# A change to a kernel

A Trainium2 kernel in raw Bass. Each change is traced through the code before it is run; then its result is given, and at the end why.

## The inputs

The reference program's inputs, by name, type and shape:

~~~text
x: float32 [2048, 256]
adj: float32 [2048, 2048]
L0_gnn_W_neigh: float32 [256, 256]
L0_gnn_b_neigh: float32 [256]
L0_gnn_W_self: float32 [256, 256]
L0_gnn_b_self: float32 [256]
L0_ffn_Wg: float32 [256, 8]
L0_ffn_bg: float32 [8]
L0_ffn_W1: float32 [8, 256, 1024]
L0_ffn_b1: float32 [8, 1024]
L0_ffn_W2: float32 [8, 1024, 256]
L0_ffn_b2: float32 [8, 256]
~~~

## The kernel

This version passes the check below. Parts that the changes do not touch are left out, as marked.

~~~python
from contextlib import ExitStack
import concourse.bass as bass
from concourse import mybir
F32 = mybir.dt.float32
F32R = mybir.dt.float32r
BF16 = mybir.dt.bfloat16
I32 = mybir.dt.int32
U32 = mybir.dt.uint32
ALU = mybir.AluOpType
ACT = mybir.ActivationFunctionType
AX = mybir.AxisListType
Rows = bass.IndirectOffsetOnAxis
P = 128
EPS = 1e-5
TOPK = 2
SLOT = 2 * P
NOWHERE = float(1 << 20)
def gnn_moe_kernel(nc, x, adj_t, wn_t, ws_t, b_neigh, b_self, wg, bg, w12, b1_t, b2, out):
    N, D = x.shape
    E, F = b1_t.shape[0], b1_t.shape[1] * b1_t.shape[2]
    T = N // P
    DC = D // P
    FC = F // P
    G1 = D + 2
    HALF = N // 2
    WW = DC * F + FC * D
    WCH = WW // 4
    MAIN = 2 * SLOT
    FIXED = E * (MAIN // SLOT)
    EARLY = 2
    SEEN = T - 6
    FIRST_SLOTS = [(h, e) for h in range(MAIN // SLOT) for e in range(EARLY)]
    MORE = (N + SLOT - MAIN) // P
    OVER = max(min(e * MORE, (TOPK * N + EARLY * SLOT - e * MAIN + e * (P - 1)) // P) for e in range(1, E + 1))
    TURNS = (OVER + 1) // 2
    SOON = 3
    NS = 2 * TURNS + 2
    RING = 4
    RW = D + 4
    TOKEN, DROP, FIRST = D, D + 1, D + 2
    assert T % RING == 0 and T >= 3 * RING and DC == 2 and FC % 2 == 0 and WCH == F
    CAP = N + SLOT + MAIN
    rows = nc.dram_tensor("rows", (E * CAP, RW), F32, kind="Internal").ap()
    with ExitStack() as ctx:
        def sb(name, shape, dt=F32):
            return ctx.enter_context(nc.sbuf_tensor(name, shape, dt))
        def sem(name):
            return ctx.enter_context(nc.semaphore(name))
        def sems(name, n=2):
            return [sem(f"{name}{j}") for j in range(n)]
        ident = sb("ident", [P, P])
        upper = sb("upper", [P, P], BF16)
        wa = sb("wa", [P, 2, WW // 2], F32R)
        ones = sb("ones", [P, P], BF16)
        iota_e = sb("iota_e", [P, E])
        tokens = sb("tokens", [P, T])
        row_no = sb("row_no", [P, MAIN // P])
        wg_sb = sb("wg_sb", [P, DC, E])
        bg_sb = sb("bg_sb", [P, E])
        bias_n = sb("bias_n", [P, D])
        bias_s = sb("bias_s", [P, D])
        bias = sb("bias", [P, D])
        x_sb = sb("x_sb", [P, T, D])
        self_sb = sb("self_sb", [P, T, D])
        stats = sb("stats", [P, T, 6])
        mv = sb("mv", [P, T, 2])
        ln = sb("ln", [P, 4, T])
        hn = sb("hn", [P, 2, D])
        adj_raw = sb("adj_raw", [P, 2, N])
        split = sb("split", [P, max(4 * WW, T * (G1 + D) + 4 * N)], F32R)
        zt = sb("zt", [P, 4 * D], F32R)
        x1 = sb("x1", [P, 2, D])
        xt = sb("xt", [P, D])
        zr = sb("zr", [P, RING, RW])
        ztf = sb("ztf", [P, D])
        sm = sb("sm", [P, 16])
        lg = sb("lg", [P, E])
        top = sb("top", [P, 2, 8])
        top_i = sb("top_i", [P, 2, 8], U32)
        hot = sb("hot", [P, TOPK, E])
        hot_pos = sb("hot_pos", [P, TOPK, E])
        mask = sb("mask", [P, 2, E], BF16)
# ... lines 83 to 91 left out
        more = sb("more", [P, E, MORE])
# ... lines 93 to 130 left out
        def adj_split(b, part):
            at = T * (G1 + D) + (2 * b + part) * N
            return split[:, at:at + N]
        def w_half(v, part, layer):
            if v == 0 and layer == 0:
                return wa[:, part, :]
            at = T * (G1 + D) + part * (WW // 2) if v == 0 else (2 * part + layer) * (WW // 2)
            return split[:, at:at + WW // 2]
        def w_chunk(v, part, c):
            return w_half(v, part, c // 2)[:, c % 2 * WCH:c % 2 * WCH + WCH]
        gw_raw = y_c[:].rearrange("p b j d -> p (b j d)").rearrange("p (c f) -> p c f", c=DC)
        gw_hi = h_hi[:, 0:FC // 2, :].rearrange("p a t -> p (a t)").rearrange("p (c f) -> p c f", c=DC)
        gw_lo = h_hi[:, FC // 2:FC, :].rearrange("p a t -> p (a t)").rearrange("p (c f) -> p c f", c=DC)
        both = ctx.enter_context(nc.psum_tensor("both", [P, 2, 512], F32))
        bank = [both[:, j, :] for j in range(2)] + [ctx.enter_context(nc.psum_tensor(f"bank{j}", [P, 512], F32)) for j in range(2, 8)]
        x_in = sems("x_in", 4)
        gw_in, bias_in = sem("gw_in"), sem("bias_in")
        consts = sem("consts")
        ones_ready = sem("ones_ready")
        dve_own = sem("dve_own")
        var_all, std_all = sem("var_all"), sem("std_all")
        gw_split = sem("gw_split")
        hn_ready, ht_ps, ht_hi, ht_lo = sem("hn_ready"), sem("ht_ps"), sem("ht_hi"), sem("ht_lo")
        gs_ps, g_hi_ready, g_done = sem("gs_ps"), sem("g_hi_ready"), sem("g_done")
        adj_in = sems("adj_in")
        adj_hi, adj_lo = sem("adj_hi"), sem("adj_lo")
        acc_done, acc_read = sem("acc_done"), sem("acc_read")
        var_ready, std_ready, z_ready = sem("var_ready"), sem("std_ready"), sem("z_ready")
        x1_out = sems("x1_out")
        zt_r_ps, zt_r_sb, logit_ps = sem("zt_r_ps"), sem("zt_r_sb"), sem("logit_ps")
        mask_ready, rank_ps, slot_ready = sem("mask_ready"), sem("rank_ps"), sem("slot_ready")
        route = sem("route")
        hot_used = sem("hot_used")
        tail_ready = sem("tail_ready")
        row_out = [sems(f"row_out{r}_") for r in range(RING)]
        table_own = sem("table_own")
# ... lines 167 to 178 left out
        passed = {e: sem(f"passed_{e}") for e in ("sp", "pool", "dve")}
        NQ = FC // 2
        RELUS = [2 + 6 * (q // 2) + 4 * (q % 2) for q in range(NQ)]
        CHOICE = 4
        LN2 = 8
        def chunked(ap, n):
            return ap if n == SLOT else ap.rearrange("p (c t) -> p c t", t=SLOT)[:, :, 0:n]
        def hidden_bank(s, q):
            return bank[2] if isinstance(s, int) and s == 0 and q == NQ - 1 else bank[2 + q]
        def settle(eng, name):
            eng.sem_inc(passed[name], 1)
        def turns_of(eng):
            eng.wait_ge(table_ready, 1)
            return eng.value_load(turns_i[0:1, 0:1], min_val=0, max_val=TURNS)
        def each_turn(eng, turns, turn):
            with eng.Fori(0, SOON) as k:
                with eng.If(k < turns):
                    turn(k)
            with eng.If(turns > SOON):
                with eng.Fori(SOON, TURNS) as k:
                    with eng.If(k < turns):
                        turn(k)
        with nc.Block() as block:
            @block.sync
            def _(sp):
                x_v = x.rearrange("(t p) d -> p t d", p=P)
                for j in range(4):
                    sp.dma_start(x_sb[:, 4 * j:4 * j + 4, :], x_v[:, 4 * j:4 * j + 4, :]).then_inc(x_in[j], 16)
                sp.dma_start(gw_raw[:, :, 0:D], wn_t.rearrange("(c p) f -> p c f", p=P)).then_inc(gw_in, 16)
                sp.dma_start(gw_raw[:, :, D:2 * D], ws_t.rearrange("(c p) f -> p c f", p=P)).then_inc(gw_in, 16)
                sp.dma_start(bias_n[:], b_neigh[None, :].to_broadcast([P, D])).then_inc(bias_in, 16)
                sp.dma_start(bias_s[:], b_self[None, :].to_broadcast([P, D])).then_inc(bias_in, 16)
                sp.dma_start(wg_sb[:], wg.rearrange("(c p) e -> p c e", p=P)).then_inc(bias_in, 16)
                sp.dma_start(bg_sb[:], bg[None, :].to_broadcast([P, E])).then_inc(bias_in, 16)
                for b in range(2):
                    sp.dma_start(adj_raw[:, b, :], adj_t[b]).then_inc(adj_in[b], 16)
                for c in range(4):
                    sp.dma_start(w_raw[:, c * WCH:c * WCH + WCH], w12[0][:, c * WCH:c * WCH + WCH]).then_inc(w_in[c], 16)
                for e in range(EARLY):
                    sp.dma_start(b1_sb[:, e, :], b1_t[e]).then_inc(b_in[e], 16)
                    sp.dma_start(b2_sb[:, e, :], b2[e:e + 1, :].to_broadcast([P, D])).then_inc(b_in[e], 16)
                sp.wait_ge(consts, 1)
                for e in range(EARLY):
                    sp.dma_start(rows[e * CAP:e * CAP + MAIN, :].rearrange("(j p) w -> p j w", p=P),
                                 zeros[:, None, :].to_broadcast([P, MAIN // P, RW])).then_inc(first_fill, 16)
                for b in range(2):
                    sp.wait_ge(adj_lo, 2 * b + 2)
                    sp.dma_start(adj_raw[:, b, :], adj_t[2 + b]).then_inc(adj_in[b], 16)
                def store(i, b):
                    sp.wait_ge(z_ready, i + 1)
                    sp.dma_start(out[bass.ds(i * P, P), :], x1[:, b, :]).then_inc(x1_out[b], 16)
                with sp.Fori(0, T // 2 - 2) as k:
                    for b in range(2):
                        store(2 * k + b, b)
                        sp.wait_ge(adj_lo, 4 * k + 2 * b + 6)
                        sp.dma_start(adj_raw[:, b, :], adj_t[bass.ds(2 * k + b + 4, 1)].rearrange("a p n -> (a p) n")).then_inc(adj_in[b], 16)
                def load_rows(b, at, n=SLOT):
                    sp.dma_start(zg[:, b, 0:n // P, :], rows[bass.ds(at, n), :].rearrange("(j p) w -> p j w", p=P)).then_inc(row_in[b], 16)
                def fill_after(e):
                    at = sp.value_load(fill_at[0:1, e:e + 1], min_val=0, max_val=E * CAP - MAIN)
                    sp.dma_start(rows[bass.ds(at, MAIN), :].rearrange("(j p) w -> p j w", p=P),
                                 zeros[:, None, :].to_broadcast([P, MAIN // P, RW])).then_inc(fill_out, 16)
                def load_weights(c, v, e):
                    hold(w_lo_ready, 4 * v - 3 + c)
                    cols = slice(c * WCH, c * WCH + WCH)
                    sp.dma_start(w_raw[:, cols], w12[bass.ds(e, 1)].rearrange("a p n -> (a p) n")[:, cols]).then_inc(w_in[c], 16)
                def load_biases(v, e):
                    sp.dma_start(b1_sb[:, v, :], b1_t[bass.ds(e, 1)].rearrange("a p n -> (a p) n")).then_inc(b_in[v], 16)
                    sp.dma_start(b2_sb[:, v, :], b2[bass.ds(e, 1), :].to_broadcast([P, D])).then_inc(b_in[v], 16)
                def first_row(u):
                    return sp.value_load(tab[0:1, 1, bass.ds(u, 1)], min_val=0, max_val=E * CAP - SLOT)
                def expert(u):
                    return sp.value_load(tab[0:1, 0, bass.ds(u, 1)], min_val=0, max_val=E - 1)
                def hold(s, value):
                    sp.wait_ge(s, value)
                    settle(sp, "sp")
                def rows_free(s):
                    hold(zt_ps, s + 1)
                    hold(kept_ready, s + 1)
                    hold(coef_step, 3 * s + 3)
                def main_rows(s):
                    h, e = FIRST_SLOTS[s] if s < len(FIRST_SLOTS) else (s % 2, s // 2)
                    load_rows(s % 2, e * CAP + h * SLOT)
# ... lines 262 to 352 left out
            def _(pool):
# ... lines 354 to 373 left out
                pool.iota(row_no[:], [[P, MAIN // P]], base=0, channel_multiplier=1, allow_small_or_imprecise_dtypes=True)
                pool.iota(tokens[:], [[P, T]], base=0, channel_multiplier=1, allow_small_or_imprecise_dtypes=True).then_inc(consts, 1)
                pool.wait_ge(consts, 1)
                pool.affine_select(ident[:], ident[:], [[-1, P]], ALU.not_equal, 1.0, base=0, channel_multiplier=1)
# ... lines 378 to 381 left out
                def scatter(i, r, k):
                    pool.wait_ge(tail_ready, i + 1)
                    pool.wait_ge(slot_ready, i + 1)
                    settle(pool, "pool")
                    for c in range(TOPK):
                        pool.indirect_dma_start(rows, Rows(slot_i[:, r, c:c + 1], 0), zr[:, r, :],
                                                None).then_inc(row_out[r][c], 16)
# ... lines 389 to 393 left out
                def keep(b, n, limit):
                    m = limit.shape[-1]
                    pool.wait_ge(row_in[b], 16 * n)
                    pool.tensor_tensor(kept[:, b, None, 0:m], zg[:, b, None, 0:m, TOKEN].bitcast(I32), limit,
                                       ALU.add).then_inc(kept_ready, 1)
                def add(s, b, n, limit, m=2):
                    for j in range(2):
                        pool.wait_ge(y_added[j], 16 * (s if j < m else FIXED))
                    keep(1 - b, n, limit)
                    pool.wait_ge(kept_ready, s + 1)
                    pool.wait_ge(y_ready, 2 * s + 2)
                    settle(pool, "pool")
                    for j in range(m):
                        pool.indirect_dma_start(out, Rows(kept[:, b, j:j + 1], 0), y_c[:, b, j, :], None,
                                                bounds_check=N - 1, oob_is_err=False,
                                                compute_op=ALU.add).then_inc(y_added[j], 16)
                pool.wait_ge(past_ready, 1)
                keep(0, 1, past[:, 0:1, :])
                for s in range(FIXED):
                    if s == FIXED - 1:
                        turns = turns_of(pool)
                    add(s, s % 2, (s + 1) // 2 + 1, past[:, s + 1:s + 2, :] if s < FIXED - 1 else past_u[:, 0:1, :])
                def turn(k):
                    for b in range(2):
                        u = 2 * k + b
                        add(u + FIXED, b, k + b + FIXED // 2 + 1, past_u[:, bass.ds(u + 1, 1), :], 1)
                each_turn(pool, turns, turn)
            @block.scalar
            def _(act):
                act.wait_ge(ones_ready, 1)
                act.activation(warm[:, 0:1], ones[:, 0:1], ACT.Sqrt)
                act.wait_ge(gw_in, 32)
                act.activation(gw_hi[:], gw_raw[:], ACT.Copy).then_inc(gw_split, 1)
                act.wait_ge(var_all, 1)
                act.activation(ln[:, 1, :], ln[:, 0, :], ACT.Sqrt).then_inc(std_all, 1)
                def rows_high(i, b):
                    act.wait_ge(ht_ps, i + 1)
                    act.activation(zt[:, 2 * D * b:2 * D * b + D], bank[b][:, 0:D], ACT.Copy).then_inc(ht_hi, 1)
                def features_high(i, b):
                    act.wait_ge(gs_ps, i + 1)
                    act.activation(g_hi[:, bass.ds(i, 1), 0:D], bank[2 + b][:, None, 0:D], ACT.Copy).then_inc(g_hi_ready, 1)
                def high(i, b, half, k):
                    act.wait_ge(adj_in[b], 16 * k + 16)
                    cols = slice(half * HALF, half * HALF + HALF)
                    act.activation(adj_split(b, 0)[:, cols], adj_raw[:, b, cols], ACT.Copy).then_inc(adj_hi, 1)
                rows_high(0, 0)
                with act.Fori(0, T // 2 - 1) as k:
                    for b in range(2):
                        rows_high(2 * k + b + 1, 1 - b)
                        features_high(2 * k + b, b)
                rows_high(T - 1, 1)
                for half, i in enumerate((T - 2, T - 1)):
                    high(0, 0, half, 0)
                    features_high(i, i % 2)
                def root(i):
                    act.wait_ge(var_ready, i + 1)
                    act.activation(sm[:, 4:5], mv[:, 0, 1:2], ACT.Sqrt, bias=eps[:]).then_inc(std_ready, 1)
                def logits_in(i):
                    act.wait_ge(zt_r_ps, i + 1)
                    act.activation(ztf[:], bank[6][:, 0:D], ACT.Copy).then_inc(zt_r_sb, 1)
                def tail(i, r, k):
                    b = r % 2
                    act.wait_ge(mask_ready, i + 1)
                    for c in range(TOPK):
                        act.wait_ge(row_out[r][c], 16 * k)
                    act.activation(zr[:, r, TOKEN:TOKEN + 1].bitcast(I32), tokens[:, bass.ds(i, 1)], ACT.Copy)
                    act.activation(zr[:, r, FIRST:FIRST + 1], top_i[:, b, 0:1], ACT.Copy)
                    act.activation(zr[:, r, DROP:DROP + 1], top[:, b, 0:1], ACT.Identity, scale=-1.0,
                                   bias=top[:, b, 1:2]).then_inc(tail_ready, 1)
                for half in range(2):
                    high(1, 1, half, 0)
                for i in range(2):
# ... lines 466 to 470 left out
                    root(i)
                def turn(i, r, k, tailed=True):
                    act.wait_ge(acc_done, i + 1)
                    high(i + 2, r % 2, 0, 2 * k + r // 2 + 1)
                    logits_in(i - 1)
                    high(i + 2, r % 2, 1, 2 * k + r // 2 + 1)
                    root(i)
                    if tailed:
                        tail(i - 2, (r + 2) % RING, k if r >= 2 else k - 1)
# ... lines 480 to 486 left out
                def high_w(v, c, n):
                    act.wait_ge(w_in[c], 16 * n)
                    act.activation(w_chunk(v, 0, c), w_raw[:, c * WCH:c * WCH + WCH], ACT.Copy).then_inc(w_hi_ready, 1)
                def high_z(s, n):
                    act.wait_ge(zt_ps, s + 1)
                    act.activation(chunked(zt[:, 0:2 * D], n), chunked(bank[6][:], n), ACT.Copy).then_inc(zt_hi_ready, 1)
                def drop(s, b, rows_n, n):
                    act.wait_ge(row_in[b], 16 * rows_n)
                    if not isinstance(s, int) or s >= 1:
                        act.wait_ge(coef_step, 3 * s)
                    act.activation(ex[:, 0:n // P], zg[:, b, 0:n // P, DROP], ACT.Exp).then_inc(ex_ready, 1)
                def relu(s, q, v, n):
                    act.wait_ge(hid_ps, NQ * s + q + 1)
                    if not isinstance(s, int) or s > 0 or q >= 2:
                        act.wait_ge(hid_lo, NQ * s + q - 1)
                    for c in range(2):
                        source = hidden_bank(s, q)[:, c * SLOT:c * SLOT + n]
                        bias = b1_sb[:, v, 2 * q + c:2 * q + c + 1]
                        act.activation(h_raw[:, q % 2, c * SLOT:c * SLOT + n], source, ACT.Relu, bias=bias).then_inc(hid_relu, 1)
                        if q % 2:
                            act.activation(h_hi[:, 2 * q + c, 0:n], source, ACT.Relu, bias=bias).then_inc(hid_relu, 1)
                def slot(s, b, v, rows_n, biases_n, chunks, weights_n, n=SLOT):
                    drop(s, b, rows_n, n)
# ... lines 510 to 523 left out
                def results(s, b, m):
                    act.wait_ge(y_biased, s + 1)
                    act.wait_ge(coef_step, 3 * s + 3)
                    if not isinstance(s, int) or s >= 2:
                        act.wait_ge(y_added[0], 16 * s - 16)
                        act.wait_ge(y_added[1], 16 * s - 16 if m == 2 else 16 * FIXED)
                    for j in range(m):
                        act.activation(y_c[:, b, j, :], y_b[:, j * D:j * D + D], ACT.Copy,
                                       scale=coef[:, b, j:j + 1]).then_inc(y_ready, 2 // m)
                def pair(k):
                    for v in range(2):
                        for h in range(2):
                            slot(4 * k + 2 * v + h, h, v, 2 * k + v + 1, k + 1, (2 * h, 2 * h + 1), 2 * k + v + 2)
# ... lines 537 to 568 left out
                    pair(k)
                results(FIXED - 1, 1, 2)
                turns = turns_of(act)
                def turn(k):
                    for b in range(2):
                        slot(2 * k + b + FIXED, b, b, k + FIXED // 2 + 1, k + E // 2 + 1, (0, 1, 2, 3), 2 * k + b + E + 2, P)
                    results(2 * k + FIXED + 1, 1, 1)
                each_turn(act, turns, turn)
            @block.vector
            def _(dve):
                own = [0]
                def link(ins):
                    own[0] += 1
                    ins.then_inc(dve_own, 1)
                    dve.wait_ge(dve_own, own[0])
                for j in range(4):
                    dve.wait_ge(x_in[j], 16)
                    for t in range(4 * j, 4 * j + 4):
                        last = dve.bn_stats(stats[:, t, :], x_sb[:, t, :])
                    if j > 0:
                        for t in range(4 * j - 4, 4 * j):
                            dve.bn_aggr(mv[:, t, :], stats[:, t, :])
                    link(last)
                for t in range(T - 4, T):
                    last = dve.bn_aggr(mv[:, t, :], stats[:, t, :])
                link(last)
                dve.tensor_scalar(ln[:, 0, :], mv[:, :, 1], EPS, None, ALU.add).then_inc(var_all, 1)
                dve.wait_ge(std_all, 1)
                link(dve.reciprocal(ln[:, 1, :], ln[:, 1, :]))
                link(dve.tensor_tensor(ln[:, 2, :], ln[:, 0, :], ln[:, 1, :], ALU.mult))
                link(dve.tensor_tensor(ln[:, 2, :], ln[:, 2, :], ln[:, 1, :], ALU.mult))
                link(dve.tensor_scalar(ln[:, 2, :], ln[:, 2, :], -0.5, 1.5, ALU.mult, ALU.add))
                link(dve.tensor_tensor(ln[:, 3, :], ln[:, 1, :], ln[:, 2, :], ALU.mult))
                def normed(i, b):
                    dve.tensor_scalar(hn[:, b, None, :], x_sb[:, bass.ds(i, 1), :], mv[:, bass.ds(i, 1), 0], ln[:, 3, bass.ds(i, 1)],
                                      ALU.subtract, ALU.mult).then_inc(hn_ready, 1)
                normed(0, 0)
                normed(1, 1)
                dve.wait_ge(gw_split, 1)
                dve.tensor_tensor(gw_lo[:], gw_raw[:], gw_hi[:], ALU.subtract).then_inc(gw_split, 1)
                dve.wait_ge(bias_in, 64)
                link(dve.tensor_tensor(bias[:], bias_n[:], bias_s[:], ALU.add))
                def rows_low(i, b, more=True):
                    dve.wait_ge(ht_hi, i + 1)
                    dve.tensor_tensor(zt[:, 2 * D * b + D:2 * D * b + 2 * D], bank[b][:, 0:D], zt[:, 2 * D * b:2 * D * b + D],
                                      ALU.subtract).then_inc(ht_lo, 1)
                    if more:
                        normed(i + 2, b)
                def features(i, b):
                    dve.wait_ge(g_hi_ready, i + 1)
                    dve.tensor_tensor(g_lo[:, bass.ds(i, 1), :], bank[2 + b][:, None, 0:D], g_hi[:, bass.ds(i, 1), 0:D],
                                      ALU.subtract)
                    dve.tensor_tensor(self_sb[:, bass.ds(i, 1), :], bank[2 + b][:, None, D:2 * D], bias[:, None, :],
                                      ALU.add).then_inc(g_done, 1)
                def low(i, b, half, k):
                    dve.wait_ge(adj_hi, 2 * i + half + 1)
                    cols = slice(half * HALF, half * HALF + HALF)
                    dve.tensor_tensor(adj_split(b, 1)[:, cols], adj_raw[:, b, cols], adj_split(b, 0)[:, cols],
                                      ALU.subtract).then_inc(adj_lo, 1)
                rows_low(0, 0)
                with dve.Fori(0, T // 2 - 2) as k:
                    for b in range(2):
                        rows_low(2 * k + b + 1, 1 - b)
                        features(2 * k + b, b)
                for i in range(T - 4, T):
                    if i + 1 < T:
                        rows_low(i + 1, (i + 1) % 2, more=i + 3 < T)
                    features(i, i % 2)
                    if i == T - 2:
                        low(0, 0, 0, 0)
                first = own[0]
                low(0, 0, 1, 0)
                for half in range(2):
                    low(1, 1, half, 0)
                dve.wait_ge(g_done, T)
                dve.wait_ge(consts, 2)
                def pick(i, b, step):
                    if step > 0:
                        dve.wait_ge(route, CHOICE * i + step)
                    if step == 0:
                        dve.wait_ge(logit_ps, i + 1)
                        dve.tensor_tensor(lg[:], bank[7][:, 0:E], bg_sb[:], ALU.add).then_inc(route, 1)
                    if step == 1:
                        if not isinstance(i, int) or i >= 2:
                            dve.wait_ge(tail_ready, i - 1)
                        settle(dve, "dve")
# ... lines 655 to 658 left out
                    if step == 3:
                        dve.tensor_tensor(hot[:], iota_e[:, None, :].to_broadcast([P, TOPK, E]),
                                          top_i[:, b, 0:TOPK, None].to_broadcast([P, TOPK, E]), ALU.is_equal).then_inc(route, 1)
                    if step == 4:
                        dve.tensor_tensor(mask[:, b, :], hot[:, 0, :], hot[:, 1, :], ALU.add).then_inc(mask_ready, 1)
                tn = [0]
                def tlink(ins):
                    tn[0] += 1
                    ins.then_inc(table_own, 1)
                    dve.wait_ge(table_own, tn[0])
                def place(i, r, k, step):
                    if step == 0:
                        dve.wait_ge(rank_ps, i + 1)
                        if isinstance(i, int) and i == SEEN - 1:
                            tlink(dve.tensor_copy(seen[:], bank[5][:, E:E + EARLY]))
                            tlink(dve.tensor_scalar(soon[:], seen[:], float(SLOT), None, ALU.min))
                            dve.tensor_scalar(gap[0:1, 0:EARLY], soon[0:1, :], -1.0, float(SLOT), ALU.mult, ALU.add).then_inc(gap_ready, 1)
                        dve.tensor_tensor(hot_pos[:], hot[:], bank[5][:, None, 0:E].to_broadcast([P, TOPK, E]),
                                          ALU.mult).then_inc(hot_used, 1)
                    if step == 1:
                        if not isinstance(i, int) or i >= RING:
# ... lines 680 to 682 left out
                        with nc.allow_low_precision(reason="row numbers, exact in float32 and as integers"):
                            dve.tensor_reduce(slot_i[:, r, :], hot_pos[:], AX.X, ALU.add).then_inc(slot_ready, 1)
                def turn(i, r, k4, choose=True, placed=True, lows=True):
                    b, k = r % 2, 2 * k4 + r // 2
                    def after(n, plain=False):
                        dve.wait_ge(dve_own, LN2 * i + first + n)
                        if plain:
                            settle(dve, "dve")
                    def placing(step):
                        place(i - 3, (r + 1) % RING, k4 if r == 3 else k4 - 1, step)
                    dve.wait_ge(acc_done, i + 1)
                    dve.tensor_scalar(sm[:, 0:1], bank[b][:, D:D + 1], EPS, None, ALU.add).then_inc(dve_own, 1)
                    if placed:
                        placing(0)
                    after(1)
                    dve.reciprocal(sm[:, 1:2], sm[:, 0:1]).then_inc(dve_own, 1)
                    if choose:
                        pick(i - 2, b, 0)
                    after(2)
                    dve.scalar_tensor_tensor(out=xt[:, None, :], in0=bank[b][:, None, 0:D], scalar=sm[:, 1:2],
                                             in1=self_sb[:, bass.ds(i, 1), :], op0=ALU.mult, op1=ALU.add).then_inc(acc_read, 1)
                    if placed:
                        placing(1)
# ... lines 706 to 709 left out
                    dve.scalar_tensor_tensor(out=x1[:, b, None, :], in0=xt[:, None, :], scalar=0.0, in1=x_sb[:, bass.ds(i, 1), :],
                                             op0=ALU.max, op1=ALU.add).then_inc(dve_own, 1)
                    if choose:
                        pick(i - 2, b, 2)
# ... lines 714 to 717 left out
                    after(3)
                    dve.bn_stats(stats[:, 0, :], x1[:, b, :]).then_inc(dve_own, 1)
                    if choose:
                        pick(i - 2, b, 3)
                    after(4, plain=True)
                    dve.bn_aggr(mv[:, 0, :], stats[:, 0, :]).then_inc(var_ready, 1)
                    if choose:
                        pick(i - 2, b, 4)
# ... lines 726 to 729 left out
                    dve.wait_ge(std_ready, i + 1)
                    dve.reciprocal(sm[:, 5:6], sm[:, 4:5]).then_inc(dve_own, 1)
                    after(5)
                    dve.scalar_tensor_tensor(out=sm[:, 6:7], in0=sm[:, 5:6], scalar=-0.5, in1=sm[:, 5:6],
                                             op0=ALU.mult, op1=ALU.mult).then_inc(dve_own, 1)
                    after(6)
                    dve.scalar_tensor_tensor(out=sm[:, 7:8], in0=mv[:, 0, 1:2], scalar=EPS, in1=sm[:, 6:7],
                                             op0=ALU.add, op1=ALU.mult).then_inc(dve_own, 1)
                    after(7)
                    dve.scalar_tensor_tensor(out=sm[:, 8:9], in0=sm[:, 7:8], scalar=1.5, in1=sm[:, 5:6],
                                             op0=ALU.add, op1=ALU.mult).then_inc(dve_own, 1)
                    after(8)
                    if not isinstance(i, int) or i >= RING:
                        for c in range(TOPK):
                            dve.wait_ge(row_out[r][c], 16 * k4)
                    dve.tensor_scalar(zr[:, r, 0:D], x1[:, b, :], mv[:, 0, 0:1], sm[:, 8:9], ALU.subtract,
                                      ALU.mult).then_inc(z_ready, 1)
                for i in range(RING):
                    turn(i, i, 0, choose=i >= 2, placed=i >= 3)
# ... lines 749 to 751 left out
                def counts():
# ... lines 753 to 762 left out
                    tlink(dve.tensor_tensor(past_f[:, 2 * EARLY:FIXED, :].rearrange("p (e h) j -> p e (h j)", h=2),
                                            row_no[:, None, :].to_broadcast([P, E - EARLY, MAIN // P]),
                                            cnt[:, EARLY:E, None].to_broadcast([P, E - EARLY, MAIN // P]), ALU.is_ge))
                    dve.tensor_scalar(past[:], past_f[:], NOWHERE, None, ALU.mult).then_inc(past_ready, 1)
                def units():
                    def over(ap):
                        return ap[:, None, :].to_broadcast([P, NS, E])
# ... lines 770 to 795 left out
                    dve.tensor_copy(tab[:, 1, :], tab_f[:, 5, :])
                    dve.tensor_scalar(past_u[:, :, 0], past_uf[:], NOWHERE, None, ALU.mult).then_inc(table_ready, 1)
                def low_w(v, c, w):
                    dve.wait_ge(w_hi_ready, 4 * w + c + 1)
                    dve.tensor_tensor(w_chunk(v, 1, c), w_raw[:, c * WCH:c * WCH + WCH], w_chunk(v, 0, c),
                                      ALU.subtract).then_inc(w_lo_ready, 1)
                def low_z(s, n):
                    dve.wait_ge(zt_hi_ready, s + 1)
                    dve.tensor_tensor(chunked(zt[:, 2 * D:4 * D], n), chunked(bank[6][:], n), chunked(zt[:, 0:2 * D], n),
                                      ALU.subtract).then_inc(zt_lo_ready, 1)
                def coefs(s, b, expert, n):
                    m = n // P
                    dve.wait_ge(ex_ready, s + 1)
                    if not isinstance(s, int) or s >= 2:
                        dve.wait_ge(y_ready, 2 * s - 2)
                    dve.scalar_tensor_tensor(out=num[:, 0:m], in0=zg[:, b, 0:m, FIRST], scalar=expert, in1=ex[:, 0:m],
                                             op0=ALU.is_equal, op1=ALU.max)
                    dve.tensor_scalar(den[:, 0:m], ex[:, 0:m], 1.0, None, ALU.add).then_inc(coef_step, 1)
                    dve.wait_ge(coef_step, 3 * s + 1)
                    dve.reciprocal(den[:, 0:m], den[:, 0:m]).then_inc(coef_step, 1)
                    dve.wait_ge(coef_step, 3 * s + 2)
                    dve.tensor_tensor(coef[:, b, 0:m], den[:, 0:m], num[:, 0:m], ALU.mult).then_inc(coef_step, 1)
                def hidden(s, q, n):
                    dve.wait_ge(hid_relu, RELUS[-1] * s + RELUS[q])
                    raw = chunked(h_raw[:, q % 2, :], n)
                    hi, lo = (chunked(h[:, 2 * q:2 * q + 2, :].rearrange("p a t -> p (a t)"), n) for h in (h_hi, h_lo))
                    if q % 2 == 0:
                        dve.tensor_copy(hi, raw).then_inc(hid_hi, 1)
                        dve.wait_ge(hid_hi, NQ // 2 * s + q // 2 + 1)
                    dve.tensor_tensor(lo, raw, hi, ALU.subtract).then_inc(hid_lo, 1)
                def biased(s, v, n):
                    m = n // P
                    dve.wait_ge(y_ps, s + 1)
                    if not isinstance(s, int) or s >= 1:
                        dve.wait_ge(y_ready, 2 * s)
                    dve.tensor_tensor(y_b[:, 0:m * D].rearrange("p (j d) -> p j d", j=m), both[:, 0:m, 0:D],
                                      b2_sb[:, v, None, :].to_broadcast([P, m, D]), ALU.add).then_inc(y_biased, 1)
                def slot(s, b, v, chunks, w, expert, n=SLOT):
                    coefs(s, b, expert, n)
# ... lines 835 to 849 left out
                def pair(k):
                    for v in range(2):
                        for h in range(2):
                            slot(4 * k + 2 * v + h, h, v, (2 * h, 2 * h + 1), 2 * k + v + 1, iota_e[:, bass.ds(2 * k + v, 1)])
# ... lines 854 to 859 left out
                def placed(i):
                    for step in range(2):
                        place(i, i % RING, i // RING, step)
                def picked(i):
                    for step in range(5):
                        pick(i, i % 2, step)
# ... lines 866 to 889 left out
                def turn(k):
                    for b in range(2):
                        slot(2 * k + b + FIXED, b, b, (0, 1, 2, 3), 2 * k + b + E + 1, tab_f[:, 0, bass.ds(2 * k + b, 1)], P)
                each_turn(dve, turns, turn)
            @block.tensor
            def _(pe):
                pe.wait_ge(consts, 2)
                def rows_t(i, b):
                    pe.wait_ge(hn_ready, i + 1)
                    if not isinstance(i, int) or i >= 2:
                        pe.wait_ge(ht_lo, i - 1)
                    for c in range(DC):
                        last = pe.transpose(bank[b][:, c * P:c * P + P], hn[:, b, c * P:c * P + P], ident[:])
                    last.then_inc(ht_ps, 1)
                def products(out_ap, terms):
                    for n, (o, w, m) in enumerate(terms):
                        last = pe.matmul(o, w, m, start=(n == 0), stop=(n == len(terms) - 1), skip_group_check=True)
                    return last
                def features(i, b):
                    pe.wait_ge(ht_lo, i + 1)
                    if not isinstance(i, int) or i >= 2:
                        pe.wait_ge(g_done, i - 1)
                    hi, lo = zt[:, 2 * D * b:2 * D * b + D], zt[:, 2 * D * b + D:2 * D * b + 2 * D]
                    terms = []
                    for c in range(DC):
                        cc = slice(c * P, c * P + P)
                        terms += [(bank[2 + b][:], hi[:, cc], gw_hi[:, c, :]), (bank[2 + b][:], hi[:, cc], gw_lo[:, c, :]),
                                  (bank[2 + b][:], lo[:, cc], gw_hi[:, c, :])]
                    products(None, terms).then_inc(gs_ps, 1)
                rows_t(0, 0)
                rows_t(1, 1)
                pe.wait_ge(gw_split, 2)
                for i in range(2):
                    features(i, i)
# ... lines 924 to 930 left out
                def aggregate(b, j0, j1):
                    hi, lo = adj_split(b, 0), adj_split(b, 1)
                    for j in range(j0, j1):
                        jj = slice(j * P, j * P + P)
                        pe.matmul(bank[b][:, 0:G1], hi[:, jj], g_hi[:, j, :], start=(j == 0), stop=False, skip_group_check=True)
                        pe.matmul(bank[b][:, 0:D], hi[:, jj], g_lo[:, j, :], start=False, stop=False, skip_group_check=True)
                        last = pe.matmul(bank[b][:, 0:G1], lo[:, jj], g_hi[:, j, :], start=False, stop=(j == T - 1),
                                         skip_group_check=True)
                    return last
                def transpose_z(i, r):
                    pe.wait_ge(z_ready, i + 1)
                    if not isinstance(i, int) or i >= 1:
                        pe.wait_ge(zt_r_sb, i)
                    for c in range(DC):
                        last = pe.transpose(bank[6][:, c * P:c * P + P], zr[:, r, c * P:c * P + P], ident[:])
                    last.then_inc(zt_r_ps, 1)
                def logits(i):
                    pe.wait_ge(zt_r_sb, i + 1)
                    if not isinstance(i, int) or i >= 1:
                        pe.wait_ge(route, CHOICE * i - CHOICE + 1)
                    for c in range(DC):
                        last = pe.matmul(bank[7][:, 0:E], ztf[:, c * P:c * P + P], wg_sb[:, c, :], start=(c == 0), stop=(c == DC - 1))
                    last.then_inc(logit_ps, 1)
                def ranks(i, b):
                    if isinstance(i, int) and i == 0:
                        pe.matmul(bank[5][:, 0:2 * E], ones[:], first_rows[:], start=True, stop=True, skip_group_check=True)
                    else:
                        pe.wait_ge(hot_used, i)
                        pe.matmul(bank[5][:, 0:E], others[:], mask[:, 1 - b, :], start=False, stop=True, skip_group_check=True)
                    if isinstance(i, int) and i == SEEN:
                        pe.wait_ge(gap_ready, 1)
                        pe.matmul(bank[5][:, 0:E], ones[:], gap[:], start=False, stop=True, skip_group_check=True)
                    pe.wait_ge(mask_ready, i + 1)
                    pe.matmul(bank[5][:, E:2 * E], ones[:], mask[:, b, :], start=False, stop=True, skip_group_check=True)
                    pe.matmul(bank[5][:, 0:E], upper[:], mask[:, b, :], start=False, stop=True,
                              skip_group_check=True).then_inc(rank_ps, 1)
                def transpose_slot(s, b, n, m=2):
                    pe.wait_ge(row_in[b], 16 * n)
                    if not isinstance(s, int) or s >= 1:
                        pe.wait_ge(zt_lo_ready, s)
                    for j in range(m):
                        for c in range(DC):
                            last = pe.transpose(bank[6][:, c * SLOT + j * P:c * SLOT + j * P + P], zg[:, b, j, c * P:c * P + P], ident[:])
                    last.then_inc(zt_ps, 1)
                def tile(i, r, back=3, first=False):
                    b = r % 2
                    pe.wait_ge(adj_lo, 2 * i + 1)
                    if back >= 2:
                        pe.wait_ge(acc_read, i - 1)
                    aggregate(b, 0, T // 4)
                    if back >= 2:
                        transpose_z(i - 2, (r + 2) % RING)
                    aggregate(b, T // 4, T // 2)
                    pe.wait_ge(adj_lo, 2 * i + 2)
                    if back >= 2:
                        logits(i - 2)
                    if first:
                        aggregate(b, T // 2, T // 2 + 2)
                        pe.wait_ge(zt_r_sb, T - 2)
                        transpose_slot(0, 0, 1)
                        aggregate(b, T // 2 + 2, T - 2)
                    else:
                        aggregate(b, T // 2, T - 2)
                    if back >= 3:
                        ranks(i - 3, 1 - b)
                    aggregate(b, T - 2, T).then_inc(acc_done, 1)
                pe.wait_ge(g_done, T)
                for i in range(RING):
                    tile(i, i, back=i)
                with pe.Fori(1, T // RING - 1) as k:
                    for r in range(RING):
                        tile(RING * k + r, r)
                for i in range(T - RING, T):
                    tile(i, i % RING, first=i == T - 1)
                def hidden(s, q, v, n):
                    z_hi, z_lo = zt[:, 0:2 * D], zt[:, 2 * D:4 * D]
                    w_hi, w_lo = w_half(v, 0, 0), w_half(v, 1, 0)
                    for c in range(2):
                        o = hidden_bank(s, q)[:, c * SLOT:c * SLOT + n]
                        terms = []
                        for d in range(DC):
                            f = slice(d * F + (2 * q + c) * P, d * F + (2 * q + c) * P + P)
                            t = slice(d * SLOT, d * SLOT + n)
                            terms += [(o, w_hi[:, f], z_hi[:, t]), (o, w_hi[:, f], z_lo[:, t]), (o, w_lo[:, f], z_hi[:, t])]
                        last = products(o, terms)
                    last.then_inc(hid_ps, 1)
                def second(s, c, v, n):
                    w_hi, w_lo = w_half(v, 0, 1), w_half(v, 1, 1)
# ... lines 1019 to 1043 left out
                for c in range(FC):
# ... lines 1045 to 1050 left out
                    last = second(0, c, 0, SLOT)
                last.then_inc(y_ps, 1)
                pe.wait_ge(hot_used, T)
                pe.matmul(bank[5][:, 0:E], others[:], mask[:, 1, :], start=False, stop=True,
                          skip_group_check=True).then_inc(rank_ps, 1)
                def slot(s, b, v, w, next_rows, n=SLOT):
                    pe.wait_ge(zt_lo_ready, s + 1)
# ... lines 1058 to 1069 left out
                    for c in range(FC):
                        last = second(s, c, v, n)
                    last.then_inc(y_ps, 1)
                def pair(k):
                    for v in range(2):
                        for h in range(2):
                            slot(4 * k + 2 * v + h, h, v, 2 * k + v, 2 * k + v + h + 1)
# ... lines 1077 to 1082 left out
                def turn(k):
                    for b in range(2):
                        slot(2 * k + b + FIXED, b, b, 2 * k + b + E, k + b + FIXED // 2 + 1, P)
                each_turn(pe, turns, turn)
def kernel(x, adj, L0_gnn_W_neigh, L0_gnn_b_neigh, L0_gnn_W_self, L0_gnn_b_self, L0_ffn_Wg, L0_ffn_bg,
# ... lines 1088 to 1110 left out
    for name, a in arrays.items():
        arrays[name] = a = np.ascontiguousarray(a)
        args[name] = nc.dram_tensor(name, a.shape, mybir.dt.from_np(a.dtype), kind="ExternalInput").ap()
    out = nc.dram_tensor("out", x.shape, F32, kind="ExternalOutput").ap()
# ... lines 1115 to 1117 left out
~~~

## The check

Each version is built for the chip and then run in the instruction-level simulator with its race detector on. The run must end, and the outputs must be finite and agree with the reference within bounds. A version can fail by a data race, a semaphore race, a deadlock, NaN or inf, wrong values, a read of memory that it has not written, or a refusal by the build. The simulator fills memory that was never written with NaN and refuses most reads of bytes that still belong to an earlier tile.

## Change 1, to the kernel above

~~~diff
--- before.py
+++ after.py
@@ -64,7 +64,7 @@
         self_sb = sb("self_sb", [P, T, D])
         stats = sb("stats", [P, T, 6])
         mv = sb("mv", [P, T, 2])
-        ln = sb("ln", [P, 4, T])
+        ln = sb("ln", [P, 6, T])
         hn = sb("hn", [P, 2, D])
         adj_raw = sb("adj_raw", [P, 2, N])
         split = sb("split", [P, max(4 * WW, T * (G1 + D) + 4 * N)], F32R)
@@ -144,11 +144,11 @@
         both = ctx.enter_context(nc.psum_tensor("both", [P, 2, 512], F32))
         bank = [both[:, j, :] for j in range(2)] + [ctx.enter_context(nc.psum_tensor(f"bank{j}", [P, 512], F32)) for j in range(2, 8)]
         x_in = sems("x_in", 4)
-        gw_in, bias_in = sem("gw_in"), sem("bias_in")
+        gw_in, bias_in, gate_in = sem("gw_in"), sem("bias_in"), sem("gate_in")
         consts = sem("consts")
         ones_ready = sem("ones_ready")
         dve_own = sem("dve_own")
-        var_all, std_all = sem("var_all"), sem("std_all")
+        var_all, std_all, ln_ready = sem("var_all"), sem("std_all"), sem("ln_ready")
         gw_split = sem("gw_split")
         hn_ready, ht_ps, ht_hi, ht_lo = sem("hn_ready"), sem("ht_ps"), sem("ht_hi"), sem("ht_lo")
         gs_ps, g_hi_ready, g_done = sem("gs_ps"), sem("g_hi_ready"), sem("g_done")
@@ -202,14 +202,17 @@
             @block.sync
             def _(sp):
                 x_v = x.rearrange("(t p) d -> p t d", p=P)
-                for j in range(4):
+                def load_x(j):
                     sp.dma_start(x_sb[:, 4 * j:4 * j + 4, :], x_v[:, 4 * j:4 * j + 4, :]).then_inc(x_in[j], 16)
+                load_x(0)
                 sp.dma_start(gw_raw[:, :, 0:D], wn_t.rearrange("(c p) f -> p c f", p=P)).then_inc(gw_in, 16)
                 sp.dma_start(gw_raw[:, :, D:2 * D], ws_t.rearrange("(c p) f -> p c f", p=P)).then_inc(gw_in, 16)
                 sp.dma_start(bias_n[:], b_neigh[None, :].to_broadcast([P, D])).then_inc(bias_in, 16)
                 sp.dma_start(bias_s[:], b_self[None, :].to_broadcast([P, D])).then_inc(bias_in, 16)
-                sp.dma_start(wg_sb[:], wg.rearrange("(c p) e -> p c e", p=P)).then_inc(bias_in, 16)
-                sp.dma_start(bg_sb[:], bg[None, :].to_broadcast([P, E])).then_inc(bias_in, 16)
+                for j in range(1, 4):
+                    load_x(j)
+                sp.dma_start(wg_sb[:], wg.rearrange("(c p) e -> p c e", p=P)).then_inc(gate_in, 16)
+                sp.dma_start(bg_sb[:], bg[None, :].to_broadcast([P, E])).then_inc(gate_in, 16)
                 for b in range(2):
                     sp.dma_start(adj_raw[:, b, :], adj_t[b]).then_inc(adj_in[b], 16)
                 for c in range(4):
@@ -422,10 +425,17 @@
             def _(act):
                 act.wait_ge(ones_ready, 1)
                 act.activation(warm[:, 0:1], ones[:, 0:1], ACT.Sqrt)
+                def root_of(j):
+                    act.wait_ge(var_all, j + 1)
+                    act.activation(ln[:, 1, 4 * j:4 * j + 4], ln[:, 0, 4 * j:4 * j + 4], ACT.Sqrt).then_inc(std_all, 1)
+                def normed(i):
+                    if i % 4 == 0:
+                        act.wait_ge(ln_ready, i // 4 + 1)
+                    act.activation(hn[:, i % 2, None, :], x_sb[:, i:i + 1, :], ACT.Identity, scale=ln[:, 4, i:i + 1],
+                                   bias=ln[:, 5, i:i + 1]).then_inc(hn_ready, 1)
+                root_of(0)
                 act.wait_ge(gw_in, 32)
                 act.activation(gw_hi[:], gw_raw[:], ACT.Copy).then_inc(gw_split, 1)
-                act.wait_ge(var_all, 1)
-                act.activation(ln[:, 1, :], ln[:, 0, :], ACT.Sqrt).then_inc(std_all, 1)
                 def rows_high(i, b):
                     act.wait_ge(ht_ps, i + 1)
                     act.activation(zt[:, 2 * D * b:2 * D * b + D], bank[b][:, 0:D], ACT.Copy).then_inc(ht_hi, 1)
@@ -436,11 +446,17 @@
                     act.wait_ge(adj_in[b], 16 * k + 16)
                     cols = slice(half * HALF, half * HALF + HALF)
                     act.activation(adj_split(b, 0)[:, cols], adj_raw[:, b, cols], ACT.Copy).then_inc(adj_hi, 1)
+                normed(0)
+                normed(1)
                 rows_high(0, 0)
-                with act.Fori(0, T // 2 - 1) as k:
-                    for b in range(2):
-                        rows_high(2 * k + b + 1, 1 - b)
-                        features_high(2 * k + b, b)
+                normed(2)
+                for i in range(T - 2):
+                    rows_high(i + 1, 1 - i % 2)
+                    if i in (1, 5, 9):
+                        root_of(i // 4 + 1)
+                    if i + 3 < T:
+                        normed(i + 3)
+                    features_high(i, i % 2)
                 rows_high(T - 1, 1)
                 for half, i in enumerate((T - 2, T - 1)):
                     high(0, 0, half, 0)
@@ -581,39 +597,30 @@
                     own[0] += 1
                     ins.then_inc(dve_own, 1)
                     dve.wait_ge(dve_own, own[0])
-                for j in range(4):
-                    dve.wait_ge(x_in[j], 16)
-                    for t in range(4 * j, 4 * j + 4):
-                        last = dve.bn_stats(stats[:, t, :], x_sb[:, t, :])
-                    if j > 0:
-                        for t in range(4 * j - 4, 4 * j):
-                            dve.bn_aggr(mv[:, t, :], stats[:, t, :])
-                    link(last)
-                for t in range(T - 4, T):
+                def moments(t):
+                    if t % 4 == 0:
+                        dve.wait_ge(x_in[t // 4], 16)
+                    link(dve.bn_stats(stats[:, t, :], x_sb[:, t, :]))
                     last = dve.bn_aggr(mv[:, t, :], stats[:, t, :])
-                link(last)
-                dve.tensor_scalar(ln[:, 0, :], mv[:, :, 1], EPS, None, ALU.add).then_inc(var_all, 1)
-                dve.wait_ge(std_all, 1)
-                link(dve.reciprocal(ln[:, 1, :], ln[:, 1, :]))
-                link(dve.tensor_tensor(ln[:, 2, :], ln[:, 0, :], ln[:, 1, :], ALU.mult))
-                link(dve.tensor_tensor(ln[:, 2, :], ln[:, 2, :], ln[:, 1, :], ALU.mult))
-                link(dve.tensor_scalar(ln[:, 2, :], ln[:, 2, :], -0.5, 1.5, ALU.mult, ALU.add))
-                link(dve.tensor_tensor(ln[:, 3, :], ln[:, 1, :], ln[:, 2, :], ALU.mult))
-                def normed(i, b):
-                    dve.tensor_scalar(hn[:, b, None, :], x_sb[:, bass.ds(i, 1), :], mv[:, bass.ds(i, 1), 0], ln[:, 3, bass.ds(i, 1)],
-                                      ALU.subtract, ALU.mult).then_inc(hn_ready, 1)
-                normed(0, 0)
-                normed(1, 1)
-                dve.wait_ge(gw_split, 1)
-                dve.tensor_tensor(gw_lo[:], gw_raw[:], gw_hi[:], ALU.subtract).then_inc(gw_split, 1)
-                dve.wait_ge(bias_in, 64)
-                link(dve.tensor_tensor(bias[:], bias_n[:], bias_s[:], ALU.add))
-                def rows_low(i, b, more=True):
+                    if t % 4 == 3:
+                        link(last)
+                        q = slice(t - 3, t + 1)
+                        dve.tensor_scalar(ln[:, 0, q], mv[:, q, 1], EPS, None, ALU.add).then_inc(var_all, 1)
+                def norms(j):
+                    q = slice(4 * j, 4 * j + 4)
+                    dve.wait_ge(std_all, j + 1)
+                    link(dve.reciprocal(ln[:, 1, q], ln[:, 1, q]))
+                    link(dve.scalar_tensor_tensor(out=ln[:, 2, q], in0=ln[:, 1, q], scalar=-0.5, in1=ln[:, 1, q],
+                                                  op0=ALU.mult, op1=ALU.mult))
+                    link(dve.tensor_tensor(ln[:, 3, q], ln[:, 2, q], ln[:, 0, q], ALU.mult))
+                    link(dve.scalar_tensor_tensor(out=ln[:, 4, q], in0=ln[:, 3, q], scalar=1.5, in1=ln[:, 1, q],
+                                                  op0=ALU.add, op1=ALU.mult))
+                    dve.scalar_tensor_tensor(out=ln[:, 5, q], in0=mv[:, q, 0], scalar=-1.0, in1=ln[:, 4, q],
+                                             op0=ALU.mult, op1=ALU.mult).then_inc(ln_ready, 1)
+                def rows_low(i, b):
                     dve.wait_ge(ht_hi, i + 1)
                     dve.tensor_tensor(zt[:, 2 * D * b + D:2 * D * b + 2 * D], bank[b][:, 0:D], zt[:, 2 * D * b:2 * D * b + D],
                                       ALU.subtract).then_inc(ht_lo, 1)
-                    if more:
-                        normed(i + 2, b)
                 def features(i, b):
                     dve.wait_ge(g_hi_ready, i + 1)
                     dve.tensor_tensor(g_lo[:, bass.ds(i, 1), :], bank[2 + b][:, None, 0:D], g_hi[:, bass.ds(i, 1), 0:D],
@@ -625,17 +632,31 @@
                     cols = slice(half * HALF, half * HALF + HALF)
                     dve.tensor_tensor(adj_split(b, 1)[:, cols], adj_raw[:, b, cols], adj_split(b, 0)[:, cols],
                                       ALU.subtract).then_inc(adj_lo, 1)
+                for t in range(4):
+                    moments(t)
+                norms(0)
+                dve.wait_ge(gw_split, 1)
+                dve.tensor_tensor(gw_lo[:], gw_raw[:], gw_hi[:], ALU.subtract).then_inc(gw_split, 1)
                 rows_low(0, 0)
-                with dve.Fori(0, T // 2 - 2) as k:
-                    for b in range(2):
-                        rows_low(2 * k + b + 1, 1 - b)
-                        features(2 * k + b, b)
-                for i in range(T - 4, T):
-                    if i + 1 < T:
-                        rows_low(i + 1, (i + 1) % 2, more=i + 3 < T)
+                rows_low(1, 1)
+                dve.wait_ge(bias_in, 32)
+                link(dve.tensor_tensor(bias[:], bias_n[:], bias_s[:], ALU.add))
+                moments(4)
+                moments(5)
+                for i in range(T):
+                    if i in (1, 5, 9):
+                        norms(i // 4 + 1)
                     features(i, i % 2)
+                    if i + 2 < T:
+                        rows_low(i + 2, i % 2)
+                    if i == 0:
+                        moments(6)
+                        moments(7)
+                    elif i <= T // 2:
+                        moments(i + T // 2 - 1)
                     if i == T - 2:
                         low(0, 0, 0, 0)
+                dve.wait_ge(gate_in, 32)
                 first = own[0]
                 low(0, 0, 1, 0)
                 for half in range(2):
@@ -995,6 +1016,7 @@
                         ranks(i - 3, 1 - b)
                     aggregate(b, T - 2, T).then_inc(acc_done, 1)
                 pe.wait_ge(g_done, T)
+                pe.wait_ge(gate_in, 32)
                 for i in range(RING):
                     tile(i, i, back=i)
                 with pe.Fori(1, T // RING - 1) as k:
~~~

### Trace

1. The diff, hunk by hunk.
 - `ln` grows from `[P, 4, T]` to `[P, 6, T]`, in SBUF.
 - New semaphores are `gate_in` and `ln_ready`.
 - SP: x chunk 0 loads first, then gw and the biases, then x chunks 1 to 3. `wg_sb` and `bg_sb` now count on `gate_in`.
 - ACT: gains `root_of(j)` (Sqrt on four columns of `ln` row 0, into row 1) and `normed(i)` (Identity into `hn`). The `Fori` is unrolled.
 - DVE: per-quarter `moments` and `norms`. `normed` goes, and the `Fori` around `rows_low` and `features` becomes a Python loop. The wait on `bias_in` is 32, and a wait on `gate_in` 32 is added.
 - PE: `pe.wait_ge(gate_in, 32)` before the tiles.

2. Sizes. `x_in` has four entries of four tiles each, so T = 16. `ln` adds 2·16·4 = 128 bytes per partition. The SBUF total cannot be formed, and the growth is small. Two semaphores are added. The unseen ones prevent a full count against the chip's 256.

3. Do the DMA counts match the new waits? `bias_in` gets two DMAs of 16 and is awaited at 32. `gate_in` gets two and is awaited at 32. Each wait needs the full total, so no partial mix of completions can satisfy it; the Trainium skill says only the full increments mean that the data has landed. SP waits on nothing before these loads.

4. Who reads `wg_sb` and `bg_sb`? PE's `logits` reads `wg_sb`. The old order came from `bias_in` 64 through `g_done`, and now `pe.wait_ge(gate_in, 32)` stands directly before tile 0. `pick` step 0 reads `bg_sb` on DVE, after `dve.wait_ge(gate_in, 32)`. `bias_n` and `bias_s` are read after `bias_in` 32, and the sum is linked before `features(0)`. All three moved orders hold.

5. `moments(t)`, coverage first. Tiles 0 to 3 come up front, then 4 and 5, then 6 and 7 at i = 0. For i = 1..8, `moments(i + 7)` gives 8..15. Each of the 16 tiles is done once. `x_in[t // 4]` is awaited at t = 0, 4, 8, 12.

6. Is `mv` safe within DVE? `link(dve.bn_stats(...))` waits for the stats before `bn_aggr` reads them; the Trainium skill warns that a same-engine read after a write is not safe without a semaphore. The `bn_aggr` of t = 0..2 carries no increment. The one at t = 3 is linked, and VectorE is strict FIFO by the skill. The later linked instructions come after those writes, just before `tensor_scalar(ln[:, 0, q], mv[:, q, 1], ...)`. The reading is ordered.

7. `norms(j)`, operand by operand. `wait_ge(std_all, j + 1)` follows ACT's `root_of(j)`, which waited `var_all` j+1. So row 0 (DVE's own write, not linked) is complete before `ln[:, 3, q]` uses it. Rows 1, 2, 3 and 4 are each linked before their reader. Row 5 increments `ln_ready`, and row 4 completed earlier. `mv[:, q, 0]` was linked in `moments`. Quarters are disjoint columns, so `root_of(1)` writing columns 4..7 does not touch columns 0..3.

8. Arithmetic. Row 2 = −0.5·r², row 3 = −0.5·r²·(var+eps), row 4 = (1.5 + row 3)·r, which is the same Newton step as the removed code. Row 5 = −mean·row 4. ACT computes x·row4 + row5 = (x − mean)·rstd. ScalarE accepts `[P,1]` scale and bias operands as pointers, per the Trainium skill's `out = func(scale * in + bias)`. The values agree.

9. ACT's read of `x_sb`: ACT itself has no wait on `x_in`. Is it ordered? `normed(i)` for i = 0, 4, 8, 12 waits `ln_ready` i//4+1. DVE raised that after its `x_in[i // 4]` wait and its statistics. The chain covers the DMA write of the same four tiles.

10. Can `hn[:, i % 2]` be overwritten while PE transposes it? `normed(0)` and `normed(1)` fill fresh slots. `normed(2)` overwrites slot 0 after `rows_high(0)`, which waits `ht_ps` 1. In the loop, `normed(i + 3)` overwrites slot (i+1)%2, last read by `rows_t(i + 1)`. `rows_high(i + 1)` waits `ht_ps` i+2 just before on ACT. At i = 12, `normed(15)` follows `ht_ps` 14, which covers tile 13. `hn_ready` is raised only by ACT, 16 times in order.

11. Start-up deadlock? ACT: `root_of(0)` needs `var_all` 1, from tiles 0..3. ACT then splits gw (needs `gw_in` 32), then `normed(0)` needs `ln_ready` 1. DVE: `norms(0)` needs `std_all` 1, then waits `gw_split` 1. ACT's `root_of(0)` precedes the gw split, and DVE's `norms(0)` precedes its `gw_split` wait, so no cycle. PE's `rows_t(0)` needs only `consts` and `hn_ready`; then `gw_split` 2 comes from DVE's `gw_lo`.

12. Trip i = 1 on ACT: `rows_high(2)`, `root_of(1)` (`var_all` 2), `normed(4)` (`ln_ready` 2), `features_high(1)`. DVE's i = 0 does `features(0)` (`g_hi_ready` 1, raised in ACT's i = 0), `rows_low(2)` (`ht_hi` 3, raised at the start of ACT's i = 1), then `moments(6)` and `moments(7)`, giving `var_all` 2. DVE's i = 1 opens with `norms(1)` before `features(1)`, so it does not need `features_high(1)`. The cycle is absent.

13. Trips i = 5 and i = 9. `root_of(2)` needs `var_all` 3, from `moments(11)` at DVE's i = 4. Before it stand `features(4)` (`g_hi_ready` 5, ACT i = 4) and `rows_low(6)` (`ht_hi` 7, ACT's `rows_high(6)` just before `root_of(2)`). `root_of(3)` needs `moments(15)` at DVE's i = 8, behind `rows_low(10)`, and ACT's `rows_high(10)` precedes it. The `norms` calls precede `features(5)` and `features(9)`. Both resolve.

14. PE's middle loop is in left-out lines 924 to 930. Its visible helpers wait `hn_ready` i+1, `ht_lo` i−1, `ht_lo` i+1 and `g_done` i−1. DVE's sequence of `rows_low` and `features` is 0, 1, f0, 2, f1, 3, as in the removed loop. ACT's sequence of `rows_high` and `features_high` is also unchanged. Only the source of `hn_ready` moved. Normalised tile i+3 follows `rows_high(i + 1)`, where it used to follow `rows_low(i + 1)`, which itself needs that `rows_high`. The added statistics waits were closed in steps 12 and 13. `zt` and `bank[b]` keep their `ht_ps`, `ht_hi` and `ht_lo` chain, so ACT and DVE do not meet in `bank[b]`.

15. Tail. ACT's loop ends at i = 13, then `rows_high(15)`, `high`, `features_high(14)`, `high`, `features_high(15)`. DVE's `rows_low(15)` falls at i = 13 and `low(0, 0, 0, 0)` after `features(14)`, as before. `first = own[0]` is taken after every `link`, all of them in Python loops, so `LN2 * i + first + n` still matches the count of `dve_own`.

16. Weighing. No printed line yields a fault. The riskiest new access is ACT overwriting `hn` while PE may still read it, closed by `act.wait_ge(ht_ps, i + 1)` in `rows_high`. Second is the ACT/DVE handshake, closed by `norms` preceding `features`. What remains open is the unseen PE loop and any unseen user of `bias_in`. The forecast is that the version passes.

Verdict before the run: it passes the check (chance of passing: 89 in 100).

### Result

The version passed the check. It also gave the right result on a Trainium2 chip.

## Why change 1 passed

A near version deadlocked:

~~~text
DeadlockException: Deadlock detected!
simulate(): machine quiescent with 29 timeline(s) still parked — deadlock:
  core 0 I-1246: parked on SemWait { wait: SyncWait { sync_type: semaphore, id: 140, ant_name: Some("tail_ready"), wait_mode: sem_ge_reg, wait_value: None, wait_reg: Some("Pool_tmp_1242") }, receive_overhead_ns: 8 }
  core 0 I-1676: parked on SemWait { wait: SyncWait { sync_type: semaphore, id: 110, ant_name: Some("var_all"), wait_mode: sem_ge_imm, wait_value: Some(2), wait_reg: None }, receive_overhead_ns: 8 }
[cut]
~~~

From that version to this one:

~~~diff
--- before.py
+++ after.py
@@ -453,9 +453,9 @@
                 for i in range(T - 2):
                     rows_high(i + 1, 1 - i % 2)
+                    if i in (1, 5, 9):
+                        root_of(i // 4 + 1)
                     if i + 3 < T:
                         normed(i + 3)
                     features_high(i, i % 2)
-                    if i in (0, 4, 8):
-                        root_of(i // 4 + 1)
                 rows_high(T - 1, 1)
                 for half, i in enumerate((T - 2, T - 1)):
~~~

The likeliest break was the ACT/DVE handshake. `root_of(1)` waits for `var_all` 2, which DVE raises in `moments(7)`, at its i = 0. That comes behind `rows_low(2)`, which waits for `ht_hi` 3. Only ACT's `rows_high(2)`, the first call of its trip i = 1, raises that count.

In this version `root_of(i // 4 + 1)` runs for i in (1, 5, 9), after `rows_high(i + 1)`, so `ht_hi` 3 is already on its way when ACT waits. DVE then calls `norms(1)` before `features(1)`, so `normed(4)` gets `ln_ready` 2 without needing `features_high(1)`.

The near version ran `root_of(1)` at the end of trip i = 0. ACT waited for `var_all` 2, DVE for `ht_hi` 3, and the `rows_high(2)` that raises it stood behind ACT's wait. The message shows I-1676 parked on `var_all` with value 2, which is that `root_of(1)`. The DVE wait is not among the printed lines, so its part is likely rather than shown. The `tail_ready` wait on Pool is likely only downstream.

The rule comes from the code: an engine runs its stream in order, so a wait must not stand ahead of an instruction that its own increment depends on. The version also gave the right result on a chip.

The trace in hindsight. The forecast was right; step 12 decided it, tracing `ht_hi` 3 to `rows_high(2)` "at the start of ACT's i = 1", ahead of `root_of(1)`.

Step 16, "closed by `norms` preceding `features`", names too little: the lines of the near version's diff leave that DVE order alone, and it deadlocked. `rows_high(i + 1)` ahead of `root_of` is also required; steps 12 and 13 have it.

Step 15, "all of them in Python loops", is false: the `bias` link, `norms(0)`, `moments(4)` and `moments(5)` stand outside any loop. The count of `first` is unaffected.

Step 14 rested on left-out PE lines. The pass settles, for the check, its open PE loop and any unseen `bias_in` user.

To carry over. When a wait is moved into an unrolled loop shared by two in-order engines, trace the awaited increment back through the other engine's earlier waits, and check that none of them needs an instruction placed after the moved wait on its own engine.
